# Graph diffusion layer followed by gated adjacency-masked multi-head attention over 8192 nodes

A Trainium2 kernel in raw Bass, and a series of changes to it. Each change is traced through the code, then its result is given.

The kernel streams an 8192 by 8192 adjacency matrix in two column halves of 64 row blocks through the four buffers of `adj_buf`. For each block the tensor engine accumulates `xm` against it into eight PSUM banks, the scalar engine sums the signs and the negative parts of its entries, and the vector engine finds the eight largest values of each 1024-column segment, which GpSimd files into `rec`. The scaled sums in `yT` are transposed through `bank[0]` and `bank[1]` into `y_rows`, and the degree classes in `hot` give every row a rank by matmuls into `bank[2]` to `bank[5]`. The vector engine then computes `flag`, and every engine reads it to take either the dense or the sparse branch. Order between engines comes from hand-counted semaphores together with each engine's own program order.

## The inputs

The reference program's inputs, by name, type and shape:

~~~text
x: float32 [8192, 128]
adj: float32 [8192, 8192]
L0_gnn_edge_index: int32 [2, 100]
L0_gnn_L: float32 [2, 2]
L0_gnn_mass: float32 [8192]
L0_gnn_evals0: float32 [64]
L0_gnn_evals1: float32 [128]
L0_gnn_diffusion_time: float32 [2, 128]
L1_gnn_Wq: float32 [128, 128]
L1_gnn_bq: float32 [128]
L1_gnn_Wk: float32 [128, 128]
L1_gnn_bk: float32 [128]
L1_gnn_Wv: float32 [128, 128]
L1_gnn_bv: float32 [128]
L1_gnn_Ws: float32 [128, 128]
L1_gnn_bs: float32 [128]
L1_gnn_Wb: float32 [384, 1]
~~~

## The kernel

This version passes the check below. Parts that the changes do not touch are left out, as marked.

~~~python
from contextlib import ExitStack
import numpy as np
import concourse.bass as bass
from concourse import mybir
F32 = mybir.dt.float32
BF16 = mybir.dt.bfloat16
U32 = mybir.dt.uint32
I32 = mybir.dt.int32
ALU = mybir.AluOpType
ACT = mybir.ActivationFunctionType
AX_X = mybir.AxisListType.X
P = 128
N = 8192
C = 128
T = N // P
V0, V1 = 64, 128
H, HC = 4, 32
BANK = 512
HALF = N // 2
NBUF = 4
EPS = 1e-5
SCALE = float(1.0 / np.sqrt(np.float32(HC)))
FAR = 1e30
CREDIT = 1
SEG = 1024
SEGS = HALF // SEG
NCAND = N // SEG * 8
SLOTS = [k - 1 for k, tiles in ((29, 1), (16, 1), (15, 1), (14, 2), (13, 4), (12, 4), (11, 7), (10, 8), (9, 9), (8, 9),
                            (7, 8), (6, 5), (5, 3), (4, 2)) for _ in range(tiles)]
assert len(SLOTS) == T and SLOTS == sorted(SLOTS, reverse=True)
FEWEST, NCLS = 4, 16
MOST = FEWEST + NCLS - 1
ROW = 260
YW = C + 1
AT_COL, AT_VAL, AT_ID = C, C + NCAND, C + 2 * NCAND
WIDE0 = [sum(SLOTS[:j]) + j for j in range(T + 1)]
RING = 3
WAYS_SLOTS = {ways: [sum(SLOTS[j % ways:j + 1:ways]) for j in range(T)] for ways in (2, RING)}
def runs(key):
    out = []
    for j in range(T):
        if j and key(j) == key(j - 1):
            out[-1][1] += 1
        else:
            out.append([j, 1])
    return out
def for_tiles(eng, body, ways, step=None, per=None, after=None):
    if ways == 2:
        parts = runs(lambda j: (SLOTS[j], SLOTS[min(j + 2, T - 1)], j >= T - 2, j < 4))
# ... lines 50 to 66 left out
class Steps:
    def __init__(self, eng, sem, carrier=None):
        self.eng, self.sem, self.base, self.turn, self.k, self.carrier = eng, sem, 0, None, 0, carrier
    def __call__(self, ins, carry=False):
        self.k += 1
        ins.then_inc(self.sem, 1)
        past = self.base if self.turn is None else self.turn * self.per + self.base
        self.eng.wait_ge(self.sem, past + self.k)
        if carry and self.turn is not None:
            self.eng.sem_inc(self.carrier, 1)
    def mark(self, ins):
        self.k += 1
        ins.then_inc(self.sem, 1)
        return self.k
    def need(self, place):
        past = self.base if self.turn is None else self.turn * self.per + self.base
        self.eng.wait_ge(self.sem, past + place)
    def enter(self, turn, per):
        self.base += self.k
        self.turn, self.per, self.k = turn, per, 0
    def leave(self, turns):
        assert self.k == self.per, (self.k, self.per)
        self.base += turns * self.per
        self.turn, self.k = None, 0
def build_program(nc, x, adj, mass, evals0, evals1, diff_time, Wq, bq, bq_row, Wk, bk, bk_row, Wv, bv, Ws, bs, Wb, out):
    with ExitStack() as ctx:
        def sb(name, shape, dt=F32):
            return ctx.enter_context(nc.sbuf_tensor(name, shape, dt))
        def sem(name):
            return ctx.enter_context(nc.semaphore(name))
        keep = nc.dram_tensor("kept_rows", [N, 2 * C], F32, kind="Internal").ap()
        records = nc.dram_tensor("records", [N, ROW], F32, kind="Internal").ap()
        y_table = nc.dram_tensor("y_table", [N, YW], F32, kind="Internal").ap()
        kv_table = nc.dram_tensor("kv_table", [N, 2 * C], F32, kind="Internal").ap()
        xsq_rows = nc.dram_tensor("xsq_rows", [N, 3 * C], F32, kind="Internal").ap()
        REC = T * ROW
# ... lines 103 to 112 left out
        free_at = [0]
        def carve(words):
            free_at[0] += words
            return arena[:, free_at[0] - words:free_at[0]]
        KMAX = SLOTS[0]
# ... lines 118 to 122 left out
        assert free_at[0] <= adj0 + N
        free_at[0] = 0
        drawn_kv = [carve((SLOTS[b] + 1) * 2 * C) for b in range(RING)]
        qk_prod = carve((KMAX + 1) * C)
        ev_prod = [carve((SLOTS[b] + 1) * C) for b in range(RING)]
        summed = carve(N).rearrange("p (t c) -> p t c", c=C)
        free_at[0] = max(free_at[0], adj0 + N)
        cols_all = carve(WIDE0[T]).bitcast(U32)
        lower_all = carve(WIDE0[T])
        xsqkv = [carve(5 * C) for b in range(2)]
        rows_in = [carve(4 * C) for b in range(RING)]
        att = carve(C)
        logits = carve((KMAX + 1) * H)
        assert free_at[0] <= 3 * N + REC
        ident = sb("ident", [P, P])
        mass_sb = sb("mass_sb", [P, T])
        time_col = sb("time_col", [P, 2])
        neg_time = sb("neg_time", [P, 2])
        ev0 = sb("ev0", [P, V0])
# ... lines 142 to 209 left out
        NHOT = NCLS * T
# ... lines 211 to 214 left out
        bank = [ctx.enter_context(nc.psum_tensor(f"bank{b}", [P, BANK], F32)) for b in range(8)]
# ... lines 216 to 257 left out
        N_CONST = 14
        N_READY = 2 * SEGS + 6 + 2 * NCLS
# ... lines 260 to 285 left out
        root_ready = sem("root_ready")
        row_ready = sem("row_ready")
        rowT_psum = sem("rowT_psum")
        rowT_ready = sem("rowT_ready")
        lin_ready = sem("lin_ready")
        lin_used = sem("lin_used")
        xsq_stored = [sem(f"xsq_stored{b}") for b in range(2)]
        kv_stored = [sem(f"kv_stored{b}") for b in range(2)]
        x_loaded = sem("x_loaded")
        y_half = sem("y_half")
        diag_loaded = sem("diag_loaded")
        own_added = sem("own_added")
        xsq_back = [sem(f"xsq_back{b}") for b in range(RING)]
        own_back = [sem(f"own_back{b}") for b in range(RING)]
        cols_back = [sem(f"cols_back{b}") for b in range(RING)]
        drawn2 = [sem(f"drawn2{b}") for b in range(RING)]
        drawn2_used = sem("drawn2_used")
        arg_ready = sem("arg_ready")
        e_ready = sem("e_ready")
# ... lines 305 to 335 left out
        def dense_pool(pool):
            with pool.Fori(0, T) as t:
                pool.wait_ge(var_ready, t + 1)
                pool.tensor_tensor(rstd[:], moments[:, 1:2], minus_half[:, 0:1], ALU.pow).then_inc(rstd_ready, 1)
            with pool.Fori(0, T) as t:
                pool.wait_ge(var2_ready, t + 1)
                pool.tensor_tensor(rstd[:], moments[:, 1:2], minus_half[:, 0:1], ALU.pow).then_inc(rstd2_ready, 1)
# ... lines 343 to 361 left out
        def dense_tensor(pe):
            with pe.Fori(0, T) as t:
                def add_group(j):
                    pe.wait_ge(turned_sbuf[j % 2], t * 8 + (j // 2 + 1) + CREDIT)
                    for i in range(4):
                        m = 4 * j + i
                        mm = pe.matmul(bank[2][:, 0:C], turned[j % 2][:, i * P:(i + 1) * P], y_rows[:, m, 0:C],
                                       start=m == 0, stop=m == T - 1)
                    mm.then_inc(turned_used[j % 2], 1)
                    return mm
                for j in range(16):
# ... lines 373 to 393 left out
            with pe.Fori(0, T) as t:
                pe.wait_ge(q_ready, t + 1)
                for h in range(H):
                    u = t * H + h
                    for j in range(16):
                        pe.wait_ge(s_masked[j % 2], u * 8 + j // 2 + CREDIT)
                        pe.matmul(bank[6 + j % 2][:], qz[:, h, :], kT[:, j * BANK:(j + 1) * BANK],
                                  start=True, stop=True).then_inc(s_psum[j % 2], 1)
                    def add_values(j):
                        pe.wait_ge(p_sbuf[j % 2], u * 8 + (j // 2 + 1) + CREDIT)
                        for i in range(4):
                            m = 4 * j + i
                            mm = pe.matmul(bank[2][:, 0:HC], turned[j % 2][:, i * P:(i + 1) * P],
                                           v_rows[:, m, h * HC:(h + 1) * HC], start=m == 0, stop=m == T - 1)
                        mm.then_inc(p_used[j % 2], 1)
                        return mm
                    pe.wait_ge(exp_ready, u + 1)
# ... lines 411 to 422 left out
        def dense_vector(dve, step):
            def normalise(src, dst, asked, given, count):
# ... lines 425 to 427 left out
                step(dve.scalar_tensor_tensor(out=squares[:], in0=centred[:], scalar=1.0, in1=centred[:],
                                              op0=ALU.mult, op1=ALU.mult, accum_out=moments[:, 1:2]))
                dve.tensor_scalar(moments[:, 1:2], moments[:, 1:2], 1.0 / C, EPS, ALU.mult, ALU.add).then_inc(asked, 1)
                dve.wait_ge(given, count)
                return dve.tensor_scalar(dst, centred[:], rstd[:], None, ALU.mult)
            with dve.Fori(0, T) as t:
# ... lines 434 to 446 left out
                dve.tensor_tensor(v_rows[:, t, :], bank[5][:, 2 * P:3 * P], b_all[:, 3 * C:], ALU.add)
                dve.tensor_tensor(kept[:, C:], bank[5][:, 3 * P:], b_all[:, 0:C], ALU.add).then_inc(kept_ready, 1)
                step.leave(T)
            for h in range(H):
                last = dve.memset(qz[:, h, :], 0.0)
            step(last)
            with dve.Fori(0, T) as t:
# ... lines 454 to 458 left out
                for h in range(H):
                    rows = slice(h * HC, (h + 1) * HC)
                    last = dve.tensor_copy(qz[rows, h, :], qT[rows, bass.ds(t * P, P)])
                last.then_inc(q_ready, 1)
                for h in range(H):
                    u = t * H + h
                    dve.wait_ge(p_psum[0], u * 8 + CREDIT)
                    dve.wait_ge(p_psum[1], u * 8 + CREDIT)
                    for j in range(16):
                        dve.wait_ge(s_psum[j % 2], u * 8 + (j // 2 + 1))
                        dve.scalar_tensor_tensor(
                            out=scores[:, j * BANK:(j + 1) * BANK], in0=bank[6 + j % 2][:], scalar=SCALE,
                            in1=adj_buf[j // 8][:, (j % 8) * BANK:(j % 8 + 1) * BANK],
                            op0=ALU.mult, op1=ALU.add).then_inc(s_masked[j % 2], 1)
                    dve.wait_ge(s_masked[0], u * 8 + 8 + CREDIT)
                    dve.wait_ge(s_masked[1], u * 8 + 8 + CREDIT)
# ... lines 475 to 488 left out
                    dve.tensor_scalar(cat[:, 0:C].rearrange("p (c h) -> p h c", h=H)[:, h, :], bank[2][:, 0:HC],
                                      inv[:, h:h + 1], None, ALU.mult).then_inc(head_used, 1)
                dve.wait_ge(head_used, t * H + H + CREDIT)
                dve.wait_ge(kept_back, t * 16 + 16)
                dve.tensor_copy(cat[:, C:2 * C], kept_in[:, C:])
                step(dve.tensor_tensor(cat[:, 2 * C:], cat[:, 0:C], kept_in[:, C:], ALU.subtract))
                step(dve.tensor_tensor(prod[:], cat[:], Wb_rows[:], ALU.mult))
                dve.reduce_sum(beta[:, 0:1], prod[:], AX_X).then_inc(logit_ready, 1)
                dve.wait_ge(beta_ready, t + 1)
                step(dve.tensor_scalar(beta[:, 2:3], beta[:, 1:2], 1.0, None, ALU.add))
# ... lines 499 to 505 left out
        def at(first, turn, ways=2):
            return first + ways * turn
        def stored(first, turn, ways=2):
            return 16 * (first // ways) + 16 * turn
        def gathered(first, turn, ways):
            return 16 * SLOTS[first] * turn + 16 * WAYS_SLOTS[ways][first]
        def own_and_slots(first, turn, ways):
            return bass.ds(WIDE0[first] + ways * (SLOTS[first] + 1) * turn, SLOTS[first] + 1)
        def slots_of(first, turn, ways):
            return bass.ds(WIDE0[first] + 1 + ways * (SLOTS[first] + 1) * turn, SLOTS[first])
        def carry(eng, carrier, turn):
            if not isinstance(turn, int):
                eng.sem_inc(carrier, 1)
        def closed(tiles):
            return tiles - 3
        def sparse_sync(sp):
            sp.wait_ge(sorted_out, 16 * T)
            with sp.Fori(0, T) as t:
                sp.dma_start(rec[:, t, :], records[bass.ds(t * P, P), :]).then_inc(record_back, 16)
                sp.wait_ge(record_back, t * 16 + 16)
                carry(sp, carried_sp, t)
            def load_cols(first, turn):
                b, t = first % RING, at(first, turn, RING)
                if first >= RING:
                    sp.wait_ge(drawn2_used, t - (RING - 1))
                carry(sp, carried_sp, turn)
                sp.dma_start(draw2_cols[b][:, 0:SLOTS[first]], cols_all[:, slots_of(first, turn, RING)])\
                  .then_inc(cols_back[b], 16)
            def load(first, turn):
                if first >= RING:
                    load_cols(first, turn)
                b, t = first % RING, at(first, turn, RING)
                sp.dma_start(drawn_kv[b][:, 0:2 * C], kv_table[bass.ds(t * P, P), :]).then_inc(own_back[b], 16)
# ... lines 539 to 545 left out
            sp.wait_ge(final_stored, 16 * T)
        def gather(pool, table, cols, s, to, done):
            pool.indirect_dma_start(out=to, out_offset=None, in_=table,
                                    in_offset=bass.IndirectOffsetOnAxis(ap=cols[:, s:s + 1], axis=0)).then_inc(done, 16)
        def scatter(pool, table, ids, of, done):
            pool.indirect_dma_start(out=table, out_offset=bass.IndirectOffsetOnAxis(ap=ids, axis=0), in_=of,
                                    in_offset=None).then_inc(done, 16)
        def sparse_pool(pool):
            pool.wait_ge(rank_ready, 1)
# ... lines 555 to 569 left out
            def draw2(first, turn):
                b = first % RING
                pool.wait_ge(cols_back[b], stored(first, turn, RING) + 16)
                carry(pool, carried_pool, turn)
                for s in range(SLOTS[first]):
                    gather(pool, kv_table, draw2_cols[b], s, drawn_kv[b][:, (s + 1) * 2 * C:(s + 2) * 2 * C], drawn2[b])
            def store_out(last, now):
                for t in range(last, now):
                    scatter(pool, out, id_all[:, t:t + 1], summed[:, t, :], final_stored)
# ... lines 579 to 591 left out
            def close_batch(tiles):
                if closed(tiles) > batches[-1]:
                    if len(batches) > 1:
                        pool.wait_ge(final_ready, len(batches) - 1)
                        store_out(batches[-2], batches[-1])
                    power(closed(tiles))
# ... lines 598 to 603 left out
        def sparse_scalar(act):
            def store_xsq(first, turn):
                p, t = first % 2, at(first, turn)
                act.wait_ge(lin_used, t + 1)
                rows = bass.ds(t * P, P)
                act.dma_start(kv_table[rows, :], xsqkv[p][:, 3 * C:]).then_inc(kv_stored[p], 16)
                act.dma_start(xsq_rows[rows, :], xsqkv[p][:, 0:3 * C]).then_inc(xsq_stored[p], 16)
            def layer0(first, turn):
                t = at(first, turn)
# ... lines 613 to 620 left out
            def exp_z(first, turn):
                act.wait_ge(z_ready, at(first, turn, RING) + 1)
                act.activation(small[:, 20:21], small[:, 16:17], ACT.Exp, scale=-1.0).then_inc(ez_ready, 1)
            def load_rows(first, turn):
                b, t = first % RING, at(first, turn, RING)
                act.dma_start(rows_in[b][:, C:], xsq_rows[bass.ds(t * P, P), :]).then_inc(xsq_back[b], 16)
# ... lines 627 to 638 left out
            def finish(tiles):
                if tiles > batches[-1]:
                    act.wait_ge(power_ready, len(batches))
                    for t in range(batches[-1], tiles):
                        last = act.activation(summed[:, t, :], summed[:, t, :], ACT.Identity,
                                              scale=inv_root_all[:, t:t + 1], bias=minus_mean_all[:, t:t + 1])
                    last.then_inc(final_ready, 1)
                    batches.append(tiles)
            for_tiles(act, layer1, RING, after=lambda tiles: finish(closed(tiles)))
            exp_z(T - 1, 0)
            finish(T)
        def sparse_tensor(pe):
            def layer0(first, turn):
                p, t = first % 2, at(first, turn)
                pe.wait_ge(drawn_used, t + 1)
                for s in range(SLOTS[first]):
                    pe.matmul(bank[p][:, 0:C], ident[:], y_prod[p][:, s * C:(s + 1) * C], start=s == 0, stop=False)
                pe.matmul(bank[p][:, 0:C], ident[:], rec[:, t, 0:C], start=False, stop=True).then_inc(pre_ready, 1)
                if first >= 1:
                    linear(first - 1, turn)
            def linear(first, turn):
                p, t = first % 2, at(first, turn)
                pe.wait_ge(row_ready, t + 1)
                pe.transpose(bank[4][:, 0:P], xsqkv[p][:, 2 * C:3 * C], ident[:]).then_inc(rowT_psum, 1)
                pe.wait_ge(rowT_ready, t + 1)
                pe.matmul(bank[6 + p][:], x1T[:], W_all[:], start=True, stop=True).then_inc(lin_ready, 1)
            for_tiles(pe, layer0, 2)
            linear(T - 1, 0)
            def layer1(first, turn):
                b = first % RING
                pe.wait_ge(drawn2_used, at(first, turn, RING) + 1)
                for s in range(SLOTS[first] + 1):
                    mm = pe.matmul(bank[b][:, 0:C], ident[:], ev_prod[b][:, s * C:(s + 1) * C], start=s == 0,
                                   stop=s == SLOTS[first])
                mm.then_inc(att_ready, 1)
            for_tiles(pe, layer1, RING)
        def sparse_vector(dve):
            step = Steps(dve, fast_step, carried)
            def wide(ap, n):
                return ap.unsqueeze(2).to_broadcast([P, ap.shape[1], n])
            def over(ap, n):
                return ap.unsqueeze(1).to_broadcast([P, n, ap.shape[1]])
# ... lines 681 to 708 left out
            def weigh_y(first, turn):
                p, t, K = first % 2, at(first, turn), SLOTS[first]
                dve.wait_ge(drawn[p], gathered(first, turn, 2))
                rows = drawn_y[p][:, 0:K * YW].rearrange("p (s w) -> p s w", w=YW)
                dve.tensor_copy(cols_all[:, slots_of(first, turn, 2)], rows[:, :, C])
                dve.tensor_tensor(y_prod[p][:, 0:K * C].rearrange("p (s c) -> p s c", c=C), rows[:, :, 0:C],
                                  wide(weight[p][:, 0:K], C), ALU.mult).then_inc(drawn_used, 1)
            def measure(first, turn):
                dve.wait_ge(pre_ready, at(first, turn) + 1)
                carry(dve, carried, turn)
                step(dve.bn_stats(stats[:], bank[first % 2][:, 0:C]), True)
                dve.bn_aggr(mom[:], stats[:]).then_inc(mean_ready, 1)
# ... lines 721 to 750 left out
            for t in range(T):
                dve.scalar_tensor_tensor(out=rec[:, t, 0:C], in0=y_rows[:, t, 0:C], scalar=diag[:, t:t + 1],
                                         in1=rec[:, t, 0:C], op0=ALU.mult, op1=ALU.add).then_inc(own_added, 1)
            dve.wait_ge(y_stored, 16 * 4)
            dve.wait_ge(own_added, T)
# ... lines 756 to 764 left out
            def layer1(first, turn):
# ... lines 766 to 810 left out
                dve.tensor_tensor(
                    ev_prod[b][:, 0:K * C].rearrange("p (s h c) -> p s h c", h=H, c=HC),
                    kv[:, :, C:].rearrange("p s (h c) -> p s h c", c=HC),
                    lg3.unsqueeze(3).to_broadcast([P, K, H, HC]), ALU.mult).then_inc(drawn2_used, 1)
                total = step.mark(dve.tensor_reduce(small[:, 4:8], lgT, AX_X, ALU.add))
                if blended_now:
# ... lines 817 to 822 left out
            def add_one(t):
                dve.wait_ge(ez_ready, t + 1)
                return step.mark(dve.tensor_scalar(small[:, 21:22], small[:, 20:21], 1.0, None, ALU.add))
            def invert():
                return step.mark(dve.reciprocal(small[:, 22:23], small[:, 21:22]))
# ... lines 828 to 834 left out
            def take_off(first):
                rows = rows_in[first % RING]
                return step.mark(dve.tensor_tensor(rows[:, 2 * C:3 * C], rows[:, 0:C], rows[:, C:2 * C], ALU.subtract))
            def sum_z(first):
                dve.scalar_tensor_tensor(out=cat[:], in0=rows_in[first % RING][:, 0:3 * C], scalar=1.0, in1=Wb_rows[:],
                                         op0=ALU.mult, op1=ALU.mult, accum_out=small[:, 16:17]).then_inc(z_ready, 1)
            def mix(first):
                rows = rows_in[first % RING]
                return step.mark(dve.scalar_tensor_tensor(out=att, in0=rows[:, 2 * C:3 * C], scalar=small[:, 22:23],
                                                          in1=rows[:, 0:C], op0=ALU.mult, op1=ALU.subtract))
            def add_x1(first, turn):
                b = first % RING
                return step.mark(dve.tensor_tensor(summed[:, at(first, turn, RING), :], rows_in[b][:, 3 * C:], att,
                                                   ALU.subtract))
            def measure_out(first, turn):
                carry(dve, carried, turn)
                return step.mark(dve.bn_stats(stats[:], summed[:, at(first, turn, RING), :]))
            def aggregate(first, turn):
                carry(dve, carried, turn)
                dve.bn_aggr(mean_var[first % RING][:], stats[:]).then_inc(aggregated, 1)
            def add_eps(first, turn):
                t = at(first, turn, RING)
                dve.wait_ge(aggregated, t + 1)
                dve.tensor_tensor(mean_var_all[:, t, :], mean_var[first % RING][:], eps_pair[:], ALU.add)\
                   .then_inc(blended, 1)
# ... lines 860 to 873 left out
            close(T - 1, T - 2)
            close(None, T - 1)
        block = ctx.enter_context(nc.Block())
        @block.sync
        def _(sp):
            def load_block(h, g, b):
                rows = bass.ds((g * NBUF + b) * P, P)
                sp.dma_start(adj_buf[b], adj[rows, h * HALF:(h + 1) * HALF]).then_inc(adj_landed[b], 16)
            load_block(0, 0, 0)
            sp.dma_start(mass_sb[:], mass).then_inc(x_loaded, 16)
            sp.dma_start(rec[:, :, 0:C], x.rearrange("(t p) c -> p t c", p=P)).then_inc(x_loaded, 16)
            load_block(0, 0, 1)
            for to, of in (
                (time_col[:], diff_time),
                (ev0[:], evals0.partition_broadcast(P)),
                (ev1[:], evals1.partition_broadcast(P)),
                (W_all[:, 0:C], Ws), (W_all[:, C:2 * C], Wq), (W_all[:, 2 * C:3 * C], Wk), (W_all[:, 3 * C:], Wv),
                (b_all[:, 0:C], bs.partition_broadcast(P)), (b_all[:, C:2 * C], bq_row.partition_broadcast(P)),
                (b_all[:, 2 * C:3 * C], bk_row.partition_broadcast(P)), (b_all[:, 3 * C:], bv.partition_broadcast(P)),
                (bq_col[:], bq), (bk_col[:], bk),
                (Wb_rows[:], Wb.rearrange("c a -> (a c)").partition_broadcast(P)),
            ):
                sp.dma_start(to, of).then_inc(loaded, 16)
            for b in range(2, NBUF):
                load_block(0, 0, b)
            sp.dma_start(diag[:], adj.rearrange("a b -> (a b)")[0:N * N:N + 1].rearrange("(t p) -> p t", p=P),
                         allow_slow_non_contiguous=True).then_inc(diag_loaded, 16)
            for h in range(2):
                with sp.Fori(1 - h, T // NBUF) as g:
                    for b in range(NBUF):
                        past = h * T + g * NBUF + (b + 1 - NBUF)
                        sp.wait_ge(adj_summed, past)
                        sp.wait_ge(cand_ready, past)
                        sp.wait_ge(counted, past)
                        load_block(h, g, b)
            sp.wait_ge(y_copied[0], 8)
            sp.wait_ge(y_copied[1], 8)
            sp.wait_ge(rank_ready, 1)
            for part in range(4):
                tiles = slice(part * T // 4, (part + 1) * T // 4)
                sp.dma_start(y_table[part * N // 4:(part + 1) * N // 4, :].rearrange("(t p) c -> p t c", p=P),
                             y_rows[:, tiles, :]).then_inc(y_stored, 16)
            sp.wait_ge(flag_ready, 1)
            dense = sp.value_load(flag[0:1, 0:1], min_val=0, max_val=1)
            with sp.If(dense):
                dense_sync(sp)
            with sp.Else():
                sparse_sync(sp)
        @block.gpsimd
        def _(pool):
            for credited in (*turned_psum, *turned_sbuf, *turned_used, x1_ready, kept_ready, kept_stored, *s_masked,
                             res_ready, *p_psum, *p_sbuf, *p_used, head_used, res_stored):
                pool.sem_inc(credited, CREDIT)
            pool.memset(ident[:], 0.0).then_inc(ident_ready, 1)
            pool.memset(minus_half[:], -0.5).then_inc(ident_ready, 1)
            pool.wait_ge(ident_ready, 2)
            pool.affine_select(out=ident[:], in_=ident[:], compare_op=ALU.not_equal, fill=1.0, base=0,
                               pattern=[[-1, P]], channel_multiplier=1).then_inc(ident_ready, 1)
            step = Steps(pool, pool_step, carried_pool)
            for h in range(2):
                for k in range(SEGS):
                    pool.memset(seg_start[h][:, 8 * k:8 * k + 8], float(h * HALF + k * SEG + 1)).then_inc(const_ready, 1)
            pool.memset(ones[:], 1.0).then_inc(const_ready, 1)
            pool.memset(no_rows[:], 0.0).then_inc(const_ready, 1)
            pool.memset(eps_col[:], EPS).then_inc(const_ready, 1)
            pool.memset(eps_pair[:, 0:1], 0.0).then_inc(const_ready, 1)
            pool.memset(eps_pair[:, 1:2], EPS).then_inc(const_ready, 1)
            step(pool.memset(tri[:], 1.0))
            pool.affine_select(out=tri[:], in_=tri[:], compare_op=ALU.is_gt, fill=0.0, base=0,
                               pattern=[[1, P]], channel_multiplier=-1).then_inc(const_ready, 1)
            for k in range(NCLS):
                pool.memset(cls[:, k:k + 1], float(MOST - k)).then_inc(const_ready, 1)
                fit = sum(n + 1 >= (MOST - k if k else SLOTS[0] + 1) for n in SLOTS) if k < NCLS - 1 else T
                pool.memset(limit[:, k:k + 1], float(fit * P)).then_inc(const_ready, 1)
            step(pool.iota(iota_i[:], [[P, T]], base=0, channel_multiplier=1))
            step(pool.tensor_copy(rec[:, :, AT_ID:AT_ID + 1].rearrange("p t a -> p (t a)"), iota_i[:]))
            step(pool.tensor_scalar(iota_i[:], iota_i[:], 1, None, ALU.add))
            step(pool.tensor_copy(rec[:, :, AT_ID + 1:AT_ID + 2].rearrange("p t a -> p (t a)"), iota_i[:]))
            step(pool.memset(rec[:, :, AT_ID + 2:ROW], 0.0))
            pool.wait_ge(const_ready, N_READY)
            def file(h, g, b):
                t = g * NBUF + b
                pool.wait_ge(cand_ready, g * NBUF + (h * T + b + 1))
                pool.sem_inc(carried_pool, 1)
                at = h * SEGS * 8
                step(pool.tensor_copy(cand_float[:], cand_col[b][:]))
                step(pool.tensor_tensor(rec[:, t, AT_COL + at:AT_COL + at + SEGS * 8], cand_float[:], seg_start[h][:],
                                        ALU.add))
                pool.tensor_copy(rec[:, t, AT_VAL + at:AT_VAL + at + SEGS * 8], cand_val[b][:]).then_inc(cand_used, 1)
            for h in range(2):
                if h:
                    half_y = yT[:, 0:HALF].rearrange("p (t v) -> p t v", v=V1)
                    pool.wait_ge(y_scaled, 8)
                    pool.tensor_tensor(half_y, half_y, decay1[:].unsqueeze(1).to_broadcast([P, T // 2, V1]), ALU.mult)\
                        .then_inc(y_half, 1)
                with pool.Fori(0, T // NBUF) as g:
                    step.enter(g, 2 * NBUF)
                    for b in range(NBUF):
                        file(h, g, b)
                    step.leave(T // NBUF)
            pool.wait_ge(flag_ready, 1)
            dense = pool.value_load(flag[0:1, 0:1], min_val=0, max_val=1)
            with pool.If(dense):
                dense_pool(pool)
            with pool.Else():
                sparse_pool(pool)
        @block.scalar
        def _(act):
            def weigh(g, b):
                t = g * NBUF + b
                act.activation(xm[b][:], rec[:, t, 0:C], ACT.Copy, scale=mass_sb[:, bass.ds(t, 1)])\
                   .then_inc(xm_ready, 1)
            def count(h, g, b):
                t = g * NBUF + b
                act.wait_ge(adj_landed[b], g * 16 + 16 * (h * (T // NBUF) + 1))
                done = g * NBUF + (h * T + b)
                if h or b or not isinstance(g, int):
                    act.wait_ge(counted, done)
                act.activation(junk[0], adj_buf[b], ACT.Sign, accum_out=n_pos[:, h, bass.ds(t, 1)])
                act.activation(junk[1], adj_buf[b], ACT.Relu, scale=-1.0, accum_out=n_neg[:, h, bass.ds(t, 1)])\
                   .then_inc(counted, 1)
            act.wait_ge(x_loaded, 32)
            for b in range(NBUF):
                weigh(0, b)
            for b in range(NBUF):
                count(0, 0, b)
            act.wait_ge(loaded, 16 * N_CONST)
            act.activation(neg_time[:], time_col[:], ACT.Copy, scale=-1.0).then_inc(neg_ready, 1)
            act.wait_ge(neg_ready, 1)
            act.activation(decay0[:], ev0[:], ACT.Exp, scale=neg_time[:, 0:1]).then_inc(decay_ready, 1)
            act.activation(decay1[:], ev1[:], ACT.Exp, scale=neg_time[:, 1:2]).then_inc(decay_ready, 1)
            act.wait_ge(decay_ready, 2)
            for h in range(2):
                if h:
                    act.wait_ge(adj_summed, T)
                    for t in range(T // 2):
                        scaled = act.activation(yT[:, t * P:(t + 1) * P], bank[t // 4][:, t % 4 * P:(t % 4 + 1) * P],
                                                ACT.Copy, scale=decay0[:, t:t + 1])
                        if t % 4 == 3:
                            scaled.then_inc(y_scaled, 1)
                with act.Fori(1 - h, T // NBUF) as g:
                    for b in range(NBUF):
                        act.wait_ge(adj_summed, h * T + g * NBUF + (b + 1 - NBUF))
                        weigh(g, b)
                        count(h, g, b)
            for j in (*range(8), *range(9, 16, 2)):
                act.wait_ge(y_turned[j % 2], j // 2 + 1)
                act.activation(y_rows[:, 4 * j:4 * j + 4, 0:C], bank[j % 2][:].rearrange("p (t c) -> p t c", c=C),
                               ACT.Copy).then_inc(y_copied[j % 2], 1)
            act.wait_ge(cand_used, 2 * T)
            act.wait_ge(counted, 2 * T)
            act.activation(junk[0].rearrange("p (t c) -> p t c", c=NCAND), rec[:, :, AT_VAL:AT_VAL + NCAND],
                           ACT.Sign, accum_out=bad[:, 0:1]).then_inc(candidates_counted, 1)
            act.wait_ge(flag_ready, 1)
            dense = act.value_load(flag[0:1, 0:1], min_val=0, max_val=1)
            with act.If(dense):
                dense_scalar(act)
            with act.Else():
                sparse_scalar(act)
        @block.tensor
        def _(pe):
            def add_block(h, g, b, first, last):
                pe.wait_ge(adj_landed[b], g * 16 + 16 * (h * (T // NBUF) + 1))
                pe.wait_ge(xm_ready, g * NBUF + (h * T + b + 1))
                for k in range(8):
                    if h and first:
                        pe.wait_ge(y_scaled, k + 1)
                    mm = pe.matmul(bank[k][:], xm[b][:], adj_buf[b][:, k * BANK:(k + 1) * BANK],
                                   start=first, stop=last)
                mm.then_inc(adj_summed, 1)
            for h in range(2):
                for b in range(NBUF):
                    add_block(h, 0, b, b == 0, False)
                with pe.Fori(1, T // NBUF - 1) as g:
                    for b in range(NBUF):
                        add_block(h, g, b, False, False)
                for b in range(NBUF):
                    add_block(h, T // NBUF - 1, b, False, b == NBUF - 1)
            pe.wait_ge(y_half, 1)
            pe.wait_ge(ident_ready, 3)
            for j in range(16):
                if j < 2:
                    pe.wait_ge(y_scaled, 8 + j + 1)
                elif j >= 8:
                    pe.wait_ge(y_scaled, j + 1)
                if j >= 2:
                    pe.wait_ge(y_copied[j % 2], j // 2)
                for i in range(4):
                    tp = pe.transpose(bank[j % 2][:, i * P:(i + 1) * P], yT[:, (4 * j + i) * P:(4 * j + i + 1) * P],
                                      ident[:])
                tp.then_inc(y_turned[j % 2], 1)
            for p in range(2):
                pe.wait_ge(y_copied[p], 8)
            pe.wait_ge(const_ready, N_READY)
            pe.wait_ge(hot_ready, 1)
            for k in range(NCLS * T // BANK):
                pe.matmul(bank[2 + k][:], tri[:], hot[:, k * BANK:(k + 1) * BANK], start=True, stop=True)
            for k in range(NCLS * T // BANK):
                mm = pe.matmul(bank[4 + k][:], ones[:], hot[:, k * BANK:(k + 1) * BANK], start=True, stop=True)
            mm.then_inc(before_ready, 1)
            pe.wait_ge(bad_ready, 1)
            pe.matmul(bank[6][0:1, 0:1], bad_bf[:], ones[:, 0:1], start=True, stop=True).then_inc(bad_psum, 1)
            pe.wait_ge(flag_ready, 1)
            dense = pe.value_load(flag[0:1, 0:1], min_val=0, max_val=1)
            with pe.If(dense):
                dense_tensor(pe)
            with pe.Else():
                sparse_tensor(pe)
        @block.vector
        def _(dve):
            step = Steps(dve, dve_step)
            def find(h, g, b):
                done = g * NBUF + (h * T + b)
                dve.wait_ge(adj_landed[b], g * 16 + 16 * (h * (T // NBUF) + 1))
                if h or not isinstance(g, int):
                    dve.wait_ge(cand_used, done - (NBUF - 1))
                if not isinstance(g, int):
                    dve.sem_inc(carried, 1)
                for k in range(SEGS):
                    last = dve.max(cand_val[b][:, 8 * k:8 * k + 8], adj_buf[b][:, k * SEG:(k + 1) * SEG])
                last.then_inc(cand_max, 1)
                dve.wait_ge(cand_max, done + 1)
                if not isinstance(g, int):
                    dve.sem_inc(carried, 1)
                for k in range(SEGS):
                    last = dve.max_index(cand_col[b][:, 8 * k:8 * k + 8], cand_val[b][:, 8 * k:8 * k + 8],
                                         adj_buf[b][:, k * SEG:(k + 1) * SEG])
                last.then_inc(cand_ready, 1)
            for h in range(2):
                if h == 0:
                    for b in range(NBUF):
                        find(0, 0, b)
                with dve.Fori(1 - h, T // NBUF) as g:
                    for b in range(NBUF):
                        find(h, g, b)
            dve.wait_ge(decay_ready, 2)
            dve.wait_ge(adj_summed, 2 * T)
            for t in range(T // 2, T):
                b, i = (t - T // 2) // 4, t % 4
                scaled = dve.scalar_tensor_tensor(
                    out=yT[:, t * P:(t + 1) * P], in0=bank[b][:, i * P:(i + 1) * P],
                    scalar=decay0[:, t:t + 1], in1=decay1[:], op0=ALU.mult, op1=ALU.mult)
                if i == 3:
                    scaled.then_inc(y_scaled, 1)
            dve.wait_ge(cand_ready, 2 * T)
            dve.wait_ge(counted, 2 * T)
            dve.wait_ge(const_ready, N_READY)
            step(dve.tensor_tensor(degree[:], n_pos[:, 0, :], n_pos[:, 1, :], ALU.add))
            step(dve.tensor_scalar(clipped[:], degree[:], float(FEWEST), float(MOST), ALU.max, ALU.min))
            dve.tensor_tensor(hot.rearrange("p (k t) -> p k t", k=NCLS), clipped[:].unsqueeze(1).to_broadcast([P, NCLS, T]),
                              cls[:].unsqueeze(2).to_broadcast([P, NCLS, T]), ALU.is_equal).then_inc(hot_ready, 1)
            for j in range(8, 16, 2):
                dve.wait_ge(y_turned[0], j // 2 + 1)
                dve.tensor_copy(y_rows[:, 4 * j:4 * j + 4, 0:C], bank[0][:].rearrange("p (t c) -> p t c", c=C))\
                   .then_inc(y_copied[0], 1)
            dve.wait_ge(before_ready, 1)
            dve.wait_ge(hot_ready, 1)
            NB = NCLS * T // BANK
            for k in range(NB):
                step(dve.tensor_tensor_scan(up[:, k * BANK:(k + 1) * BANK], bank[4 + k][:], no_rows[:],
                                            0.0 if k == 0 else up[:, k * BANK - 1:k * BANK], ALU.add, ALU.add))
            for k in range(NB):
                cut = slice(k * BANK, (k + 1) * BANK)
                last = dve.tensor_tensor(place[:, cut], up[:, cut], bank[4 + k][:], ALU.subtract)
            step(last)
            for k in range(NB):
                cut = slice(k * BANK, (k + 1) * BANK)
                last = dve.tensor_tensor(place[:, cut], place[:, cut], bank[2 + k][:], ALU.add)
            step(last)
            step(dve.tensor_tensor(place, place, hot, ALU.mult))
            step(dve.tensor_reduce(rank[:], place.rearrange("p (k t) -> p t k", k=NCLS), AX_X, ALU.add))
            dve.tensor_copy(y_rows[:, :, C], rank[:])
            dve.tensor_copy(rank_u[:], rank[:]).then_inc(rank_ready, 1)
            step(dve.tensor_tensor(bad_cls[:], up.rearrange("p (k t) -> p k t", k=NCLS)[:, :, T - 1], limit[:], ALU.is_gt))
            step(dve.reduce_sum(bad[:, 1:2], bad_cls[:], AX_X))
            step(dve.reduce_sum(bad[:, 2:3], degree[:], AX_X))
            dve.wait_ge(candidates_counted, 1)
            step(dve.tensor_tensor(bad[:, 3:4], bad[:, 2:3], bad[:, 0:1], ALU.not_equal))
            step(dve.tensor_reduce(bad[:, 4:5], n_neg[:], mybir.AxisListType.XY, ALU.max))
            step(dve.tensor_scalar(bad[:, 4:5], bad[:, 4:5], 0.0, None, ALU.not_equal))
            step(dve.reduce_max(bad[:, 5:6], degree[:], AX_X))
            step(dve.tensor_scalar(bad[:, 5:6], bad[:, 5:6], float(SLOTS[0] + 1), None, ALU.is_gt))
            step(dve.tensor_tensor(bad[:, 3:4], bad[:, 3:4], bad[:, 1:2], ALU.add))
            dve.wait_ge(diag_loaded, 16)
            step(dve.tensor_reduce(bad[:, 6:7], diag[:], AX_X, ALU.min))
            step(dve.tensor_scalar(bad[:, 6:7], bad[:, 6:7], 0.0, None, ALU.is_le))
            step(dve.reduce_sum(bad_sum[:], bad[:, 3:7], AX_X))
            dve.tensor_copy(bad_bf[:], bad_sum[:]).then_inc(bad_ready, 1)
            dve.wait_ge(bad_psum, 1)
            dve.tensor_scalar(flag[:], bank[6][0:1, 0:1], 0.0, None, ALU.is_gt).then_inc(flag_ready, 1)
            dve.wait_ge(flag_ready, 1)
            dense = dve.value_load(flag[0:1, 0:1], min_val=0, max_val=1)
            with dve.If(dense):
                dense_vector(dve, step)
            with dve.Else():
                sparse_vector(dve)
_INS = ["x", "adj", "L0_gnn_mass", "L0_gnn_evals0", "L0_gnn_evals1", "L0_gnn_diffusion_time",
        "L1_gnn_Wq", "L1_gnn_bq", "L1_gnn_bq_row", "L1_gnn_Wk", "L1_gnn_bk", "L1_gnn_bk_row", "L1_gnn_Wv", "L1_gnn_bv",
        "L1_gnn_Ws", "L1_gnn_bs", "L1_gnn_Wb"]
def kernel(**inputs):
# ... lines 1174 to 1180 left out
    for name in _INS:
# ... lines 1182 to 1186 left out
        args.append(nc.dram_tensor(f"in_{name}_dram", a.shape, _mybir.dt.from_np(a.dtype), kind="ExternalInput").ap())
    args.append(nc.dram_tensor("out_dram", (N, C), F32, kind="ExternalOutput").ap())
# ... lines 1189 to 1192 left out
~~~

## The check

Each version is built for the chip and then run in the instruction-level simulator with its race detector on. The run must end, and the outputs must be finite and agree with the reference within bounds. A version can fail by a data race (a PSUM bank conflict among them), a semaphore race, a deadlock, NaN or inf, wrong values, a read of memory that it has not written, or a refusal by the build. The simulator fills memory that was never written with NaN and refuses most reads of bytes that still belong to an earlier tile.

## Change 1, to the kernel above

This one passes the check and is taken as given; a later change starts from it.

~~~diff
--- before.py
+++ after.py
@@ -1049,6 +1049,15 @@
                         add_block(h, g, b, False, False)
                 for b in range(NBUF):
                     add_block(h, T // NBUF - 1, b, False, b == NBUF - 1)
+            def count_before():
+                pe.wait_ge(const_ready, N_READY)
+                pe.wait_ge(hot_ready, 1)
+                pe.wait_ge(y_scaled, 8 + 6)
+                for k in range(NCLS * T // BANK):
+                    pe.matmul(bank[2 + k][:], tri[:], hot[:, k * BANK:(k + 1) * BANK], start=True, stop=True)
+                for k in range(NCLS * T // BANK):
+                    mm = pe.matmul(bank[4 + k][:], ones[:], hot[:, k * BANK:(k + 1) * BANK], start=True, stop=True)
+                mm.then_inc(before_ready, 1)
             pe.wait_ge(y_half, 1)
             pe.wait_ge(ident_ready, 3)
             for j in range(16):
~~~

## Change 2, on top of change 1

This one passes the check and is taken as given; some later changes start from it.

~~~diff
--- before.py
+++ after.py
@@ -292,6 +292,7 @@
         xsq_stored = [sem(f"xsq_stored{b}") for b in range(2)]
         kv_stored = [sem(f"kv_stored{b}") for b in range(2)]
         x_loaded = sem("x_loaded")
+        x_rest_loaded = sem("x_rest_loaded")
         y_half = sem("y_half")
         diag_loaded = sem("diag_loaded")
         own_added = sem("own_added")
@@ -880,9 +881,11 @@
                 rows = bass.ds((g * NBUF + b) * P, P)
                 sp.dma_start(adj_buf[b], adj[rows, h * HALF:(h + 1) * HALF]).then_inc(adj_landed[b], 16)
             load_block(0, 0, 0)
+            x_tiles = x.rearrange("(t p) c -> p t c", p=P)
             sp.dma_start(mass_sb[:], mass).then_inc(x_loaded, 16)
-            sp.dma_start(rec[:, :, 0:C], x.rearrange("(t p) c -> p t c", p=P)).then_inc(x_loaded, 16)
-            load_block(0, 0, 1)
+            sp.dma_start(rec[:, 0:NBUF, 0:C], x_tiles[:, 0:NBUF, :]).then_inc(x_loaded, 16)
+            for b in (1, 2):
+                load_block(0, 0, b)
             for to, of in (
                 (time_col[:], diff_time),
                 (ev0[:], evals0.partition_broadcast(P)),
@@ -894,7 +897,8 @@
                 (Wb_rows[:], Wb.rearrange("c a -> (a c)").partition_broadcast(P)),
             ):
                 sp.dma_start(to, of).then_inc(loaded, 16)
-            for b in range(2, NBUF):
+            sp.dma_start(rec[:, NBUF:, 0:C], x_tiles[:, NBUF:, :]).then_inc(x_rest_loaded, 16)
+            for b in range(3, NBUF):
                 load_block(0, 0, b)
             sp.dma_start(diag[:], adj.rearrange("a b -> (a b)")[0:N * N:N + 1].rearrange("(t p) -> p t", p=P),
                          allow_slow_non_contiguous=True).then_inc(diag_loaded, 16)
@@ -1003,6 +1007,7 @@
             act.activation(decay0[:], ev0[:], ACT.Exp, scale=neg_time[:, 0:1]).then_inc(decay_ready, 1)
             act.activation(decay1[:], ev1[:], ACT.Exp, scale=neg_time[:, 1:2]).then_inc(decay_ready, 1)
             act.wait_ge(decay_ready, 2)
+            act.wait_ge(x_rest_loaded, 16)
             for h in range(2):
                 if h:
                     act.wait_ge(adj_summed, T)
@@ -1016,7 +1021,7 @@
                         act.wait_ge(adj_summed, h * T + g * NBUF + (b + 1 - NBUF))
                         weigh(g, b)
                         count(h, g, b)
-            for j in (*range(8), *range(9, 16, 2)):
+            for j in range(16):
                 act.wait_ge(y_turned[j % 2], j // 2 + 1)
                 act.activation(y_rows[:, 4 * j:4 * j + 4, 0:C], bank[j % 2][:].rearrange("p (t c) -> p t c", c=C),
                                ACT.Copy).then_inc(y_copied[j % 2], 1)
@@ -1065,6 +1070,8 @@
                     pe.wait_ge(y_scaled, 8 + j + 1)
                 elif j >= 8:
                     pe.wait_ge(y_scaled, j + 1)
+                if j == 8:
+                    count_before()
                 if j >= 2:
                     pe.wait_ge(y_copied[j % 2], j // 2)
                 for i in range(4):
@@ -1073,13 +1080,6 @@
                 tp.then_inc(y_turned[j % 2], 1)
             for p in range(2):
                 pe.wait_ge(y_copied[p], 8)
-            pe.wait_ge(const_ready, N_READY)
-            pe.wait_ge(hot_ready, 1)
-            for k in range(NCLS * T // BANK):
-                pe.matmul(bank[2 + k][:], tri[:], hot[:, k * BANK:(k + 1) * BANK], start=True, stop=True)
-            for k in range(NCLS * T // BANK):
-                mm = pe.matmul(bank[4 + k][:], ones[:], hot[:, k * BANK:(k + 1) * BANK], start=True, stop=True)
-            mm.then_inc(before_ready, 1)
             pe.wait_ge(bad_ready, 1)
             pe.matmul(bank[6][0:1, 0:1], bad_bf[:], ones[:, 0:1], start=True, stop=True).then_inc(bad_psum, 1)
             pe.wait_ge(flag_ready, 1)
@@ -1115,6 +1115,13 @@
                 with dve.Fori(1 - h, T // NBUF) as g:
                     for b in range(NBUF):
                         find(h, g, b)
+            dve.wait_ge(cand_ready, 2 * T)
+            dve.wait_ge(counted, 2 * T)
+            dve.wait_ge(const_ready, N_READY)
+            step(dve.tensor_tensor(degree[:], n_pos[:, 0, :], n_pos[:, 1, :], ALU.add))
+            step(dve.tensor_scalar(clipped[:], degree[:], float(FEWEST), float(MOST), ALU.max, ALU.min))
+            dve.tensor_tensor(hot.rearrange("p (k t) -> p k t", k=NCLS), clipped[:].unsqueeze(1).to_broadcast([P, NCLS, T]),
+                              cls[:].unsqueeze(2).to_broadcast([P, NCLS, T]), ALU.is_equal).then_inc(hot_ready, 1)
             dve.wait_ge(decay_ready, 2)
             dve.wait_ge(adj_summed, 2 * T)
             for t in range(T // 2, T):
@@ -1124,17 +1131,14 @@
                     scalar=decay0[:, t:t + 1], in1=decay1[:], op0=ALU.mult, op1=ALU.mult)
                 if i == 3:
                     scaled.then_inc(y_scaled, 1)
-            dve.wait_ge(cand_ready, 2 * T)
-            dve.wait_ge(counted, 2 * T)
-            dve.wait_ge(const_ready, N_READY)
-            step(dve.tensor_tensor(degree[:], n_pos[:, 0, :], n_pos[:, 1, :], ALU.add))
-            step(dve.tensor_scalar(clipped[:], degree[:], float(FEWEST), float(MOST), ALU.max, ALU.min))
-            dve.tensor_tensor(hot.rearrange("p (k t) -> p k t", k=NCLS), clipped[:].unsqueeze(1).to_broadcast([P, NCLS, T]),
-                              cls[:].unsqueeze(2).to_broadcast([P, NCLS, T]), ALU.is_equal).then_inc(hot_ready, 1)
-            for j in range(8, 16, 2):
-                dve.wait_ge(y_turned[0], j // 2 + 1)
-                dve.tensor_copy(y_rows[:, 4 * j:4 * j + 4, 0:C], bank[0][:].rearrange("p (t c) -> p t c", c=C))\
-                   .then_inc(y_copied[0], 1)
+            dve.wait_ge(diag_loaded, 16)
+            dve.reduce_sum(bad[:, 2:3], degree[:], AX_X)
+            dve.tensor_reduce(bad[:, 4:5], n_neg[:], mybir.AxisListType.XY, ALU.max)
+            dve.reduce_max(bad[:, 5:6], degree[:], AX_X)
+            step(dve.tensor_reduce(bad[:, 6:7], diag[:], AX_X, ALU.min))
+            dve.tensor_scalar(bad[:, 4:5], bad[:, 4:5], 0.0, None, ALU.not_equal)
+            dve.tensor_scalar(bad[:, 5:6], bad[:, 5:6], float(SLOTS[0] + 1), None, ALU.is_gt)
+            step(dve.tensor_scalar(bad[:, 6:7], bad[:, 6:7], 0.0, None, ALU.is_le))
             dve.wait_ge(before_ready, 1)
             dve.wait_ge(hot_ready, 1)
             NB = NCLS * T // BANK
~~~

## Change 3, on top of change 2

~~~diff
--- before.py
+++ after.py
@@ -1091,30 +1091,34 @@
         @block.vector
         def _(dve):
             step = Steps(dve, dve_step)
-            def find(h, g, b):
-                done = g * NBUF + (h * T + b)
-                dve.wait_ge(adj_landed[b], g * 16 + 16 * (h * (T // NBUF) + 1))
-                if h or not isinstance(g, int):
-                    dve.wait_ge(cand_used, done - (NBUF - 1))
-                if not isinstance(g, int):
+            def find(h, g, blocks):
+                done = g * NBUF + (h * T + blocks[0])
+                in_loop = not isinstance(g, int)
+                for block in blocks:
+                    dve.wait_ge(adj_landed[block], g * 16 + 16 * (h * (T // NBUF) + 1))
+                if h or in_loop:
+                    dve.wait_ge(cand_used, done - (NBUF - len(blocks)))
+                if in_loop:
                     dve.sem_inc(carried, 1)
-                for k in range(SEGS):
-                    last = dve.max(cand_val[b][:, 8 * k:8 * k + 8], adj_buf[b][:, k * SEG:(k + 1) * SEG])
-                last.then_inc(cand_max, 1)
-                dve.wait_ge(cand_max, done + 1)
-                if not isinstance(g, int):
+                segments = [(block, slice(8 * k, 8 * k + 8), slice(k * SEG, (k + 1) * SEG))
+                            for block in blocks for k in range(SEGS)]
+                for block, eight, seg in segments:
+                    last = dve.max(cand_val[block][:, eight], adj_buf[block][:, seg])
+                last.then_inc(cand_max, len(blocks))
+                dve.wait_ge(cand_max, done + len(blocks))
+                if in_loop:
                     dve.sem_inc(carried, 1)
-                for k in range(SEGS):
-                    last = dve.max_index(cand_col[b][:, 8 * k:8 * k + 8], cand_val[b][:, 8 * k:8 * k + 8],
-                                         adj_buf[b][:, k * SEG:(k + 1) * SEG])
-                last.then_inc(cand_ready, 1)
+                for block, eight, seg in segments:
+                    last = dve.max_index(cand_col[block][:, eight], cand_val[block][:, eight], adj_buf[block][:, seg])
+                    if seg.stop == HALF:
+                        last.then_inc(cand_ready, 1)
             for h in range(2):
                 if h == 0:
                     for b in range(NBUF):
-                        find(0, 0, b)
+                        find(0, 0, (b,))
                 with dve.Fori(1 - h, T // NBUF) as g:
-                    for b in range(NBUF):
-                        find(h, g, b)
+                    for b in range(0, NBUF, 2):
+                        find(h, g, (b, b + 1))
             dve.wait_ge(cand_ready, 2 * T)
             dve.wait_ge(counted, 2 * T)
             dve.wait_ge(const_ready, N_READY)
@@ -1159,17 +1163,9 @@
             dve.tensor_copy(rank_u[:], rank[:]).then_inc(rank_ready, 1)
             step(dve.tensor_tensor(bad_cls[:], up.rearrange("p (k t) -> p k t", k=NCLS)[:, :, T - 1], limit[:], ALU.is_gt))
             step(dve.reduce_sum(bad[:, 1:2], bad_cls[:], AX_X))
-            step(dve.reduce_sum(bad[:, 2:3], degree[:], AX_X))
             dve.wait_ge(candidates_counted, 1)
             step(dve.tensor_tensor(bad[:, 3:4], bad[:, 2:3], bad[:, 0:1], ALU.not_equal))
-            step(dve.tensor_reduce(bad[:, 4:5], n_neg[:], mybir.AxisListType.XY, ALU.max))
-            step(dve.tensor_scalar(bad[:, 4:5], bad[:, 4:5], 0.0, None, ALU.not_equal))
-            step(dve.reduce_max(bad[:, 5:6], degree[:], AX_X))
-            step(dve.tensor_scalar(bad[:, 5:6], bad[:, 5:6], float(SLOTS[0] + 1), None, ALU.is_gt))
             step(dve.tensor_tensor(bad[:, 3:4], bad[:, 3:4], bad[:, 1:2], ALU.add))
-            dve.wait_ge(diag_loaded, 16)
-            step(dve.tensor_reduce(bad[:, 6:7], diag[:], AX_X, ALU.min))
-            step(dve.tensor_scalar(bad[:, 6:7], bad[:, 6:7], 0.0, None, ALU.is_le))
             step(dve.reduce_sum(bad_sum[:], bad[:, 3:7], AX_X))
             dve.tensor_copy(bad_bf[:], bad_sum[:]).then_inc(bad_ready, 1)
             dve.wait_ge(bad_psum, 1)
~~~

The change makes `find` process adjacency blocks in pairs inside the loops, and deletes the later recomputation of `bad` columns 2, 4, 5 and 6. Two things are to be checked: whether the waits on `cand_used` and `cand_max` cover both blocks of a pair before `cand_val` and `cand_col` are reused or read, and whether the earlier `bad` values are complete when their later readers run.

Inside the loops `done` is the index of a pair's first block. Its two buffers last held blocks `done` - 4 and `done` - 3. `file` raises `cand_used` once per block, on its read of `cand_val[b]`, after a `step` has completed the read of `cand_col[b]`. The wait for `done - (NBUF - len(blocks))`, that is `done` - 2, therefore covers both. The last of eight `max` calls adds 2 to `cand_max`, which stood at `done`, and the wait asks for `done` + 2; the vector queue is FIFO, so all eight are complete. `seg.stop == HALF` holds once per block, so `cand_ready` still counts blocks.

The reductions into `bad` columns 2, 4 and 5 precede the `step` on column 6, and the comparisons on columns 4 and 5 precede a second `step`. Their inputs are ready: `degree` has its own `step`, `n_neg` follows `counted` at `2 * T`, and `diag` follows `diag_loaded` at 16. Later vector writes go to columns 1 and 3, and the scalar engine writes column 0. The readers of `bad[:, 2:3]` and `bad[:, 3:7]` therefore see finished values.

Verdict: it passes the check.

Result: the version passed the check.

## Change 4, on top of change 2

~~~diff
--- before.py
+++ after.py
@@ -1159,17 +1159,9 @@
             dve.tensor_copy(rank_u[:], rank[:]).then_inc(rank_ready, 1)
             step(dve.tensor_tensor(bad_cls[:], up.rearrange("p (k t) -> p k t", k=NCLS)[:, :, T - 1], limit[:], ALU.is_gt))
             step(dve.reduce_sum(bad[:, 1:2], bad_cls[:], AX_X))
-            step(dve.reduce_sum(bad[:, 2:3], degree[:], AX_X))
             dve.wait_ge(candidates_counted, 1)
             step(dve.tensor_tensor(bad[:, 3:4], bad[:, 2:3], bad[:, 0:1], ALU.not_equal))
-            step(dve.tensor_reduce(bad[:, 4:5], n_neg[:], mybir.AxisListType.XY, ALU.max))
-            step(dve.tensor_scalar(bad[:, 4:5], bad[:, 4:5], 0.0, None, ALU.not_equal))
-            step(dve.reduce_max(bad[:, 5:6], degree[:], AX_X))
-            step(dve.tensor_scalar(bad[:, 5:6], bad[:, 5:6], float(SLOTS[0] + 1), None, ALU.is_gt))
             step(dve.tensor_tensor(bad[:, 3:4], bad[:, 3:4], bad[:, 1:2], ALU.add))
-            dve.wait_ge(diag_loaded, 16)
-            step(dve.tensor_reduce(bad[:, 6:7], diag[:], AX_X, ALU.min))
-            step(dve.tensor_scalar(bad[:, 6:7], bad[:, 6:7], 0.0, None, ALU.is_le))
             step(dve.reduce_sum(bad_sum[:], bad[:, 3:7], AX_X))
             dve.tensor_copy(bad_bf[:], bad_sum[:]).then_inc(bad_ready, 1)
             dve.wait_ge(bad_psum, 1)
~~~

The change deletes the later recomputation of `bad` columns 2, 4, 5 and 6 and the second wait on `diag_loaded`, leaving the computation placed before the wait on `before_ready`. Two things are to be checked: whether those columns are complete and unchanged when `bad[:, 2:3]` and `bad[:, 3:7]` are read, and whether the remaining `diag_loaded` wait precedes every vector-engine read of `diag`.

Before `dve.wait_ge(before_ready, 1)` the vector engine reduces `degree` into columns 2 and 5, `n_neg` into column 4 and `diag` into column 6, with a `step` on the last. The comparisons on columns 4, 5 and 6 follow, again with a `step` on the last. The vector queue is strict FIFO, so each of these waits covers the instructions in front of it. `degree` passed its own `step`, and `n_neg` is final after `dve.wait_ge(counted, 2 * T)`. After them the vector engine writes columns 1 and 3, and the scalar engine's `accum_out=bad[:, 0:1]` touches column 0. The comparison on `bad[:, 2:3]` and the sum over `bad[:, 3:7]` therefore read complete, unchanged values.

One transfer fills `diag` and raises `diag_loaded` by 16. The remaining `dve.wait_ge(diag_loaded, 16)` stands directly ahead of these reductions. Before it, `find` reads `adj_buf`, the `hot` code reads `n_pos` and `cls`, and the scaling reads banks and decays. The minimum over `diag` and the later `scalar=diag[:, t:t + 1]` both follow that wait on the same engine.

Verdict: it passes the check.

Result: the version passed the check.

## Change 5, to the kernel above

~~~diff
--- before.py
+++ after.py
@@ -880,9 +880,11 @@
                 rows = bass.ds((g * NBUF + b) * P, P)
                 sp.dma_start(adj_buf[b], adj[rows, h * HALF:(h + 1) * HALF]).then_inc(adj_landed[b], 16)
             load_block(0, 0, 0)
+            x_tiles = x.rearrange("(t p) c -> p t c", p=P)
             sp.dma_start(mass_sb[:], mass).then_inc(x_loaded, 16)
-            sp.dma_start(rec[:, :, 0:C], x.rearrange("(t p) c -> p t c", p=P)).then_inc(x_loaded, 16)
-            load_block(0, 0, 1)
+            sp.dma_start(rec[:, 0:NBUF, 0:C], x_tiles[:, 0:NBUF, :]).then_inc(x_loaded, 16)
+            for b in (1, 2):
+                load_block(0, 0, b)
             for to, of in (
                 (time_col[:], diff_time),
                 (ev0[:], evals0.partition_broadcast(P)),
~~~

The change loads only the first `NBUF` tiles of `x` into `rec` and issues `load_block` for blocks 1 and 2 ahead of the constants, leaving the later loop over `range(2, NBUF)` in place. Two things are to be checked: whether all of `rec[:, :, 0:C]` is written before `weigh` reads it, and whether each value awaited on `adj_landed[2]` corresponds to one completed fill of `adj_buf[2]`.

`x_loaded` receives 16 for `mass_sb` and 16 for `rec[:, 0:NBUF, 0:C]`, so `act.wait_ge(x_loaded, 32)` passes with four of 64 tiles present. `weigh(0, b)` reads those four. `weigh(g, b)` goes on to tiles 4 to 63, whose load the diff has taken away. That is one fault, but the scalar engine reaches it only after `act.wait_ge(loaded, 16 * N_CONST)`, when all 14 constants have landed.

`load_block(0, 0, 2)` is issued in the loop over `(1, 2)` and again in `for b in range(2, NBUF)`, right after the constants are issued. Both fill all of `adj_buf[2]` and add 16 to `adj_landed[2]`, with no wait between them. The Trainium skill, "DMA: Bandwidth & Descriptors", says that sharing a queue or engine does not order two DMAs; only a wait on the first one's semaphore does.

The two writes of `adj_buf[2]` therefore race, and this is met first because the second is issued without waiting for any constant to land. The counts slip as well: group 1 awaits 32, which the duplicate can supply before that group's block arrives.

Verdict: it fails with a data race.

Result: the version failed with a data race.

~~~text
RaceCondition: Single-core race (core 0)
WRITE(arena) without proper synchronization with prior op WRITE(arena) that updates adj_landed2 to 16, but this WRITE only waited on adj_landed2 >= 0. Both are SDMA packets (numbered per (queue, engine) ring, over the whole run, in the order their producers registered them): prior is packets on HWDGE queue of SP (qSPDynamicHW) engines 0,1,2,3,4,5,6,7,8,9,10,11,12,13,14,15 (#4 on engine 0); current is packets on HWDGE queue of SP (qSPDynamicHW) engines 0,1,2,3,4,5,6,7,8,9,10,11,12,13,14,15 (#19 on engine 0): same ring (engine 0), but no packet from #4 up to (not including) #19 carries DMB or WB [cut]
[cut]
~~~
